# A change to a kernel

A Trainium2 kernel in raw Bass. Each change is traced through the code before it is run; then its result is given, and at the end why.

## The inputs

From the reference program:

~~~python
kernel_name = 'mk_adj_resnorm_d1_adj_r2_6e13eb'
_drawn_inputs = setup_inputs
def setup_inputs(seed: int=0):
    np.random.seed(seed)
    _w = jnp.asarray
    def _rec_inputs():
        import jax
        import jax.numpy as jnp
        _gk = jax.random.key(seed)
        x = -0.0002928 + 1 * jax.random.normal(jax.random.fold_in(_gk, 1), (4096, 256), jnp.float32)
        _a = jax.random.bernoulli(jax.random.fold_in(_gk, 2), 0.000976562, (4096, 4096))
        _a = jnp.logical_or(_a, jnp.swapaxes(_a, -1, -2))
        _a = jnp.logical_or(_a, jnp.eye(4096, dtype=bool))
        adj = _a.astype(jnp.int32)
        return (x, adj)
    x, adj = _rec_inputs()
    def _L0_gnn_setup():
        import jax, jax.numpy as jnp
        import numpy as np
        N = 4096
        IN_F = 256
        OUT_F = 256
        ALPHA = 0.2
        NEG_INF = -9000000000000000.0
        key = jax.random.key(seed)
        k1, k2, k3, k4, k5 = jax.random.split(key, 5)
        x = jax.random.normal(k1, (N, IN_F), dtype=jnp.float32)
        adj = jax.random.randint(k2, (N, N), 0, 2, dtype=jnp.int32)
        W = jax.random.normal(k3, (OUT_F, IN_F), dtype=jnp.float32) / np.sqrt(IN_F)
        a1 = jax.random.normal(k4, (OUT_F,), dtype=jnp.float32) / np.sqrt(2 * OUT_F)
        a2 = jax.random.normal(k5, (OUT_F,), dtype=jnp.float32) / np.sqrt(2 * OUT_F)
        return {'x': x, 'adj': adj, 'W': W, 'a1': a1, 'a2': a2}
    _L0_gnn_all = _L0_gnn_setup()
    _L0_gnn_in = {k: v for k, v in _L0_gnn_all.items() if k in ('W', 'a1', 'a2')}
    del _L0_gnn_all
    return {'x': x, 'adj': adj, 'L0_gnn_W': _L0_gnn_in['W'], 'L0_gnn_a1': _L0_gnn_in['a1'], 'L0_gnn_a2': _L0_gnn_in['a2']}
def setup_inputs(seed=0):
    import zlib
    import numpy as np
    out = dict(_drawn_inputs(seed))
    spreads = {}
    factors = {}
    for name, (base, spread) in spreads.items():
        noise = np.random.default_rng([zlib.crc32(name.encode()), seed]).standard_normal(out[name].shape)
        drawn = base * np.exp(spread * noise) if base else spread * noise
        out[name] = jnp.asarray(drawn.astype(out[name].dtype))
    for name, factor in factors.items():
        out[name] = (out[name] * factor).astype(out[name].dtype)
    return out
~~~

## The kernel

This version passes the check below.

~~~python
import concourse.bass as bass
from concourse import mybir
from contextlib import ExitStack
fp32 = mybir.dt.float32
fp16 = mybir.dt.float16
bf16 = mybir.dt.bfloat16
i32 = mybir.dt.int32
ALU = mybir.AluOpType
ACT = mybir.ActivationFunctionType
AX = mybir.AxisListType
P = 128
ALPHA = 0.2
R = 4.0
BIG = 2.0 ** 62
SHIFT = 10.0
EPS = 1e-5
HTOP = 2.0 ** 14
BANK = 512
PERIOD = 6
def gat_layer(nc, x, adj, W, a1, a2, out):
    N, F = x.shape
    NT = N // P
    KB = F // P
    NH = 2
    HC = N // NH
    NC = 4
    CC = N // NC
    CB = CC // P
    RC = 3
    HG = CC // F
    NG = NT // HG
    GC = HG * P
    TP = 2
    NP = NT // TP
    LOOPS = (NT - 3) // PERIOD
    PEELED = range(LOOPS * PERIOD + 1, NT)
    adj_v = adj.rearrange("(t p) (h c) -> t p h c", p=P, h=NH)
    x_v = x.rearrange("(t p) f -> p t f", p=P)
    out_v = out.rearrange("(t p) f -> t p f", p=P)
    ctx = ExitStack()
    with ctx:
        def sb(name, shape, dt):
            return ctx.enter_context(nc.sbuf_tensor(name, shape, dt))
        def sem(name):
            return ctx.enter_context(nc.semaphore(name))
        x_sb = sb("x_sb", [P, NT, F], fp32)
        h_hi = sb("h_hi", [P, NT, F], fp16)
        h_lo = sb("h_lo", [P, NT, F], fp16)
        d_row = sb("d_row", [P, N], fp32)
        s_col = sb("s_col", [P, NT], fp32)
        ident = sb("ident", [P, P], fp32)
        powers = sb("powers", [P, 2], fp32)
        w_sb = sb("w_sb", [P, KB, F], fp32)
        wT = sb("wT", [P, KB, F + 1], fp32)
        a12 = sb("a12", [P, KB, 2], fp32)
        a2_rep = sb("a2_rep", [P, KB, P], fp32)
        w2_rep = sb("w2_rep", [P, KB, P], fp32)
        xT = sb("xT", [P, KB, N], fp32)
        mags = sb("mags", [P, NG + 1], fp32)
        mag2 = sb("mag2", [P, 2], fp32)
        top2 = sb("top2", [P, 2], fp32)
        bound = sb("bound", [P, 1], fp32)
        pow2 = sb("pow2", [P, 1], fp32)
        rpow2 = sb("rpow2", [P, 1], fp32)
        sigma = sb("sigma", [P, 1], fp32)
        adj_sb = sb("adj_sb", [P, 2 * NH, HC], i32)
        w = sb("w", [P, 2, N], fp32)
        half_ring = RC * CC // 2
        e_hi = xT[:, 0, 0:half_ring].bitcast(fp16).rearrange("p (r c) -> p r c", r=RC)
        e_lo = xT[:, 1, 0:half_ring].bitcast(fp16).rearrange("p (r c) -> p r c", r=RC)
        wmax = sb("wmax", [P, 2, NH], fp32)
        negmax = sb("negmax", [P, 2], fp32)
        den = sb("den", [P, 3, NH], fp32)
        dsum = sb("dsum", [P, 2], fp32)
        rden = sb("rden", [P, 2], fp32)
        y = sb("y", [P, 2, F], fp32)
        ysum = sb("ysum", [P, 2], fp32)
        nmean = sb("nmean", [P, 2], fp32)
        ysq = sb("ysq", [P, 2], fp32)
        unused = sb("unused", [P, 2, F], fp32)
        veps = sb("veps", [P, 2], fp32)
        rstd = sb("rstd", [P, 2], fp32)
        o_sb = sb("o_sb", [P, 2, F], fp32)
        tp = [ctx.enter_context(nc.psum_tensor(f"tp{r}", [P, CC], fp32)) for r in range(RC)]
        acc = [ctx.enter_context(nc.psum_tensor(f"acc{r}", [P, BANK], fp32)) for r in range(2)]
        w_in = sem("w_in")
        a_in = sem("a_in")
        x_in = [sem(f"x_in{g}") for g in range(NG)]
        consts = sem("consts")
        const_step = sem("const_step")
        wT_ready = sem("wT_ready")
        wT_copied = sem("wT_copied")
        a2_ready = sem("a2_ready")
        w2_ready = sem("w2_ready")
        w2_copied = sem("w2_copied")
        xT_ready = sem("xT_ready")
        xT_even = sem("xT_even")
        xT_odd = sem("xT_odd")
        s_copied = sem("s_copied")
        drow_ready = sem("drow_ready")
        drow_copied = sem("drow_copied")
        mag_step = sem("mag_step")
        mag_ready = sem("mag_ready")
        top_ready = sem("top_ready")
        sigma_ready = sem("sigma_ready")
        h_ready = sem("h_ready")
        hhi_done = sem("hhi_done")
        hlo_done = sem("hlo_done")
        adj_in = [sem(f"adj_in{r}") for r in range(2 * NH)]
        u_done = sem("u_done")
        relu_done = sem("relu_done")
        v_done = sem("v_done")
        negmax_done = sem("negmax_done")
        exp_done = sem("exp_done")
        tp_done = sem("tp_done")
        hi_done = sem("hi_done")
        lo_done = sem("lo_done")
        prod_done = sem("prod_done")
        dsum_done = sem("dsum_done")
        rden_done = sem("rden_done")
        scaled_done = sem("scaled_done")
        sum_done = sem("sum_done")
        nmean_done = sem("nmean_done")
        square_done = sem("square_done")
        y_done = sem("y_done")
        veps_done = sem("veps_done")
        rstd_done = sem("rstd_done")
        norm_done = sem("norm_done")
        stored = [sem(f"stored{r}") for r in range(2)]
        block = ctx.enter_context(nc.Block())
        @block.sync
        def _(sp):
            sp.dma_start(w_sb[:], W.rearrange("(b p) k -> p b k", p=P)).then_inc(w_in, 16)
            with nc.allow_non_contiguous_dma(reason="2 x 256 numbers"):
                sp.dma_start(a12[:, :, 0], a1.rearrange("(b p) -> p b", p=P)).then_inc(a_in, 16)
                sp.dma_start(a12[:, :, 1], a2.rearrange("(b p) -> p b", p=P)).then_inc(a_in, 16)
            for g in range(NG):
                ts = slice(g * HG, (g + 1) * HG)
                sp.dma_start(x_sb[:, ts, :], x_v[:, ts, :]).then_inc(x_in[g], 16)
            def load(i, c, ring_used=True):
                for h in range(NH):
                    if ring_used:
                        sp.wait_ge(v_done, NH * PERIOD * i + NH * (c - 2) + h + 1)
                    r = NH * (c % 2) + h
                    sp.dma_start(adj_sb[:, r, :], adj_v[PERIOD * i + c, :, h, :]).then_inc(adj_in[r], 16)
            def store(i, c):
                sp.wait_ge(norm_done, PERIOD * i + c + 1)
                sp.dma_start(out_v[PERIOD * i + c, :, :], o_sb[:, c % 2, :]).then_inc(stored[c % 2], 16)
            LAG = 6
            for t in range(LAG):
                load(0, t, t >= 2)
            with sp.Fori(0, LOOPS) as i:
                for c in range(PERIOD):
                    load(i, c + LAG)
                    store(i, c)
            for t in range(PERIOD * LOOPS, NT):
                if t + LAG < NT:
                    load(0, t + LAG)
                store(0, t)
            for r in range(2):
                sp.wait_ge(stored[r], 16 * (NT // 2))
        @block.gpsimd
        def _(pool):
            nc.gpsimd.memset(ident[:], 0.0).then_inc(const_step, 1)
            pool.wait_ge(const_step, 1)
            nc.gpsimd.affine_select(out=ident[:], in_=ident[:], compare_op=ALU.not_equal, fill=1.0, base=0,
                                    pattern=[[-1, P]], channel_multiplier=1).then_inc(consts, 1)
            nc.gpsimd.memset(powers[:, 0:1], -1.0).then_inc(consts, 1)
            nc.gpsimd.memset(powers[:, 1:2], -0.5).then_inc(consts, 1)
            pool.wait_ge(mag_ready, 1)
            nc.gpsimd.partition_all_reduce(top2[:], mag2[:], P, bass.bass_isa.ReduceOp.max).then_inc(top_ready, 1)
            def inv_sum(i, c, ring_used=True):
                r = c % 2
                pool.wait_ge(exp_done, NH * PERIOD * i + NH * (c + 1))
                if ring_used:
                    pool.wait_ge(scaled_done, PERIOD * i + c - 1)
                nc.gpsimd.nop(nofuse=True)
                nc.gpsimd.tensor_scalar(dsum[:, r:r + 1], den[:, c % 3, 0:1], den[:, c % 3, 1:2], sigma[:, 0:1],
                                        ALU.add, ALU.mult).then_inc(dsum_done, 1)
                pool.wait_ge(dsum_done, PERIOD * i + c + 1)
                nc.gpsimd.tensor_tensor(rden[:, r:r + 1], dsum[:, r:r + 1], powers[:, 0:1],
                                        ALU.pow).then_inc(rden_done, 1)
            def add_x(i, c):
                r = c % 2
                pool.wait_ge(scaled_done, PERIOD * i + c + 1)
                nc.gpsimd.nop(nofuse=True)
                nc.gpsimd.tensor_tensor(y[:, r, :], y[:, r, :],
                                        x_sb[:, bass.ds(PERIOD * i + c, 1), :].rearrange("p t f -> p (t f)"),
                                        ALU.add).then_inc(y_done, 1)
            def minus_mean(i, c):
                r = c % 2
                pool.wait_ge(sum_done, PERIOD * i + c + 1)
                nc.gpsimd.nop(nofuse=True)
                nc.gpsimd.tensor_scalar(nmean[:, r:r + 1], ysum[:, r:r + 1], -1.0 / F, 0.0,
                                        ALU.mult, ALU.add).then_inc(nmean_done, 1)
            def normalise(i, c, ring_used=True):
                r = c % 2
                pool.wait_ge(square_done, PERIOD * i + c + 1)
                nc.gpsimd.nop(nofuse=True)
                nc.gpsimd.tensor_scalar(veps[:, r:r + 1], ysq[:, r:r + 1], 1.0 / F, EPS,
                                        ALU.mult, ALU.add).then_inc(veps_done, 1)
                pool.wait_ge(veps_done, PERIOD * i + c + 1)
                nc.gpsimd.tensor_tensor(rstd[:, r:r + 1], veps[:, r:r + 1], powers[:, 1:2],
                                        ALU.pow).then_inc(rstd_done, 1)
                pool.wait_ge(rstd_done, PERIOD * i + c + 1)
                if ring_used:
                    pool.wait_ge(stored[r], 16 * (PERIOD // 2) * i + 16 * (c // 2))
                nc.gpsimd.nop(nofuse=True)
                nc.gpsimd.tensor_scalar(o_sb[:, r, :], y[:, r, :], nmean[:, r:r + 1], rstd[:, r:r + 1],
                                        ALU.add, ALU.mult).then_inc(norm_done, 1)
            def tile(i, c):
                t = c if type(i) is int else None
                if t is None or t >= 2:
                    normalise(i, c - 2, t is None or t >= 4)
                if t is None or t < NT:
                    inv_sum(i, c, t is None or t >= 2)
                if t is None or 1 <= t <= NT:
                    add_x(i, c - 1)
                    minus_mean(i, c - 1)
            for t in range(4):
                tile(0, t)
            with pool.Fori(0, LOOPS) as i:
                for c in range(4, PERIOD + 4):
                    tile(i, c)
            for t in range(LOOPS * PERIOD + 4, NT + 2):
                tile(0, t)
        @block.scalar
        def _(act):
            def d_group(g):
                act.wait_ge(drow_ready, g + 1)
                nc.scalar.activation(d_row[:, g * GC:(g + 1) * GC], acc[g % 2][:, 0:GC], ACT.Copy,
                                     scale=(1 - ALPHA) / BIG).then_inc(drow_copied, 1)
            for g in range(NG):
                if g % 2:
                    act.wait_ge(xT_ready, g + 1)
                    nc.scalar.copy(xT[:, :, g * GC:(g + 1) * GC],
                                   tp[g % RC][:].rearrange("p (b n) -> p b n", b=KB)).then_inc(xT_odd, 1)
                if g >= 1:
                    d_group(g - 1)
            d_group(NG - 1)
            def relu(i, c, h, ring_used=True):
                if ring_used:
                    act.wait_ge(tp_done, NC * PERIOD * i + NC * (c - 2) + 2 * h + 2)
                    nc.scalar.nop(nofuse=True)
                nc.scalar.activation(w[:, c % 2, h * HC:(h + 1) * HC], d_row[:, h * HC:(h + 1) * HC], ACT.Relu,
                                     bias=s_col[:, bass.ds(PERIOD * i + c, 1)], scale=R).then_inc(relu_done, 1)
            def expo(i, c, h, ring_used=True):
                if h == 0:
                    act.wait_ge(negmax_done, PERIOD * i + c + 1)
                    if ring_used:
                        act.wait_ge(dsum_done, PERIOD * i + c - 2)
                v = w[:, c % 2, h * HC:(h + 1) * HC]
                nc.scalar.activation(v, v, ACT.Exp, bias=negmax[:, c % 2:c % 2 + 1], scale=BIG / R,
                                     accum_out=den[:, c % 3, h:h + 1]).then_inc(exp_done, 1)
            def high(i, c, k, ring_used=True):
                act.wait_ge(tp_done, NC * PERIOD * i + NC * c + k + 1)
                if ring_used:
                    act.wait_ge(prod_done, NC * PERIOD * i + NC * c + k - RC + 1)
                r = (NC * c + k + NP) % RC
                nc.scalar.copy(e_hi[:, r, :], tp[r][:]).then_inc(hi_done, 1)
            def scaled(i, c, ring_used=True):
                r = c % 2
                act.wait_ge(prod_done, NC * PERIOD * i + NC * (c + 1))
                act.wait_ge(rden_done, PERIOD * i + c + 1)
                if ring_used:
                    act.wait_ge(norm_done, PERIOD * i + c - 1)
                nc.scalar.activation(y[:, r, :], acc[r][:, 0:F], ACT.Copy, scale=rden[:, r:r + 1]
                                     ).then_inc(scaled_done, 1)
            def sum_y(i, c):
                r = c % 2
                act.wait_ge(y_done, PERIOD * i + c + 1)
                nc.scalar.activation(unused[:, 0, :], y[:, r, :], ACT.Copy,
                                     accum_out=ysum[:, r:r + 1]).then_inc(sum_done, 1)
            def square_y(i, c):
                r = c % 2
                act.wait_ge(nmean_done, PERIOD * i + c + 1)
                nc.scalar.activation(unused[:, 1, :], y[:, r, :], ACT.Square, bias=nmean[:, r:r + 1],
                                     accum_out=ysq[:, r:r + 1]).then_inc(square_done, 1)
            act.wait_ge(drow_copied, NG)
            act.wait_ge(sigma_ready, 1)
            for g in range(NP):
                act.wait_ge(h_ready, g + 1)
                hp = tp[g % RC][:].rearrange("p (t f) -> p t f", t=TP)[:, :, 0:F]
                nc.scalar.activation(h_hi[:, g * TP:(g + 1) * TP, :], hp, ACT.Copy, scale=sigma[:, 0:1]
                                     ).then_inc(hhi_done, 1)
                if g == 0:
                    act.wait_ge(s_copied, 1)
                if g < 4:
                    relu(0, g // 2, g % 2, False)
                if g == 8:
                    expo(0, 0, 0, False)
                if g == 10:
                    expo(0, 0, 1, False)
            def tile(i, c):
                t = c if type(i) is int else None
                high(i, c, 0, t != 0)
                if t is None or t + 2 < NT:
                    relu(i, c + 2, 0)
                if t is None or t >= 2:
                    square_y(i, c - 2)
                high(i, c, 1, t != 0)
                if t is None or t + 1 < NT:
                    expo(i, c + 1, 0, t is None or t >= 2)
                if t != 0:
                    scaled(i, c - 1, t is None or t >= 3)
                high(i, c, 2, t != 0)
                if t is None or t + 1 < NT:
                    expo(i, c + 1, 1)
                high(i, c, 3)
                if t is None or t + 2 < NT:
                    relu(i, c + 2, 1)
                if t != 0:
                    sum_y(i, c - 1)
            tile(0, 0)
            tile(0, 1)
            for t in range(2, PERIOD + 1):
                tile(0, t)
            with act.Fori(1, LOOPS) as i:
                for c in range(1, PERIOD + 1):
                    tile(i, c)
            for t in PEELED:
                tile(0, t)
            square_y(0, NT - 2)
            scaled(0, NT - 1)
            sum_y(0, NT - 1)
            square_y(0, NT - 1)
        @block.vector
        def _(dve):
            def magnitude(g):
                dve.wait_ge(x_in[g], 16)
                nc.vector.tensor_reduce(mags[:, g:g + 1], x_sb[:, g * HG:(g + 1) * HG, :], AX.XY, ALU.max,
                                        apply_absolute_value=True).then_inc(mag_step, 1)
            dve.wait_ge(a_in, 32)
            nc.vector.tensor_copy(a2_rep[:], a12[:, :, 1:2].broadcast_to([P, KB, P])).then_inc(a2_ready, 1)
            dve.wait_ge(wT_ready, 1)
            nc.vector.tensor_copy(wT[:, :, 0:F], tp[0][:, 0:KB * F].rearrange("p (b f) -> p b f", b=KB)
                                  ).then_inc(wT_copied, 1)
            nc.vector.tensor_copy(wT[:, :, F], tp[1][:, 0:KB]).then_inc(wT_copied, 1)
            dve.wait_ge(w2_ready, 1)
            nc.vector.tensor_copy(w2_rep[:], tp[1][:, BANK:BANK + KB * P].rearrange("p (b m) -> p b m", b=KB)
                                  ).then_inc(w2_copied, 1)
            for g in range(NG):
                if g % 2 == 0:
                    dve.wait_ge(xT_ready, g + 1)
                    nc.vector.tensor_copy(xT[:, :, g * GC:(g + 1) * GC],
                                          tp[g % RC][:].rearrange("p (b n) -> p b n", b=KB)
                                          ).then_inc(xT_even, 1)
                magnitude(g)
            nc.vector.tensor_reduce(mag2[:, 1:2], w_sb[:], AX.XY, ALU.max,
                                    apply_absolute_value=True).then_inc(mag_step, 1)
            dve.wait_ge(mag_step, NG + 1)
            nc.vector.tensor_reduce(mag2[:, 0:1], mags[:, 0:NG], AX.X, ALU.max).then_inc(mag_ready, 1)
            dve.wait_ge(top_ready, 1)
            nc.vector.tensor_scalar(bound[:], top2[:, 0:1], top2[:, 1:2], float(F), ALU.mult, ALU.mult
                                    ).then_inc(mag_step, 1)
            dve.wait_ge(mag_step, NG + 2)
            nc.vector.tensor_scalar(rpow2[:], bound[:], 1e-30, None, ALU.max).then_inc(mag_step, 1)
            dve.wait_ge(mag_step, NG + 3)
            nc.vector.tensor_scalar(pow2[:].bitcast(i32), rpow2[:].bitcast(i32), 0x7F800000, None,
                                    ALU.bitwise_and).then_inc(mag_step, 1)
            dve.wait_ge(mag_step, NG + 4)
            nc.vector.reciprocal(rpow2[:], pow2[:]).then_inc(mag_step, 1)
            dve.wait_ge(mag_step, NG + 5)
            nc.vector.tensor_scalar(sigma[:], rpow2[:], HTOP, None, ALU.mult).then_inc(sigma_ready, 1)
            def edges(i, c, h):
                r = NH * (c % 2) + h
                dve.wait_ge(adj_in[r], 16 * (PERIOD // 2) * i + 16 * (c // 2 + 1))
                nc.vector.scalar_tensor_tensor(
                    out=adj_sb[:, r, :].bitcast(fp32), in0=adj_sb[:, r, :], scalar=0.0,
                    in1=d_row[:, h * HC:(h + 1) * HC], op0=ALU.is_equal, op1=ALU.subtract).then_inc(u_done, 1)
            def scores(i, c, h):
                r = NH * (c % 2) + h
                dve.wait_ge(u_done, NH * PERIOD * i + NH * c + h + 1)
                dve.wait_ge(relu_done, NH * PERIOD * i + NH * c + h + 1)
                if h:
                    dve.wait_ge(v_done, NH * PERIOD * i + NH * c + h)
                nc.vector.nop(nofuse=True)
                v = w[:, c % 2, h * HC:(h + 1) * HC]
                nc.vector.tensor_tensor_reduce(
                    out=v, in0=v, in1=adj_sb[:, r, :].bitcast(fp32), scale=1.0,
                    scalar=(wmax[:, c % 2, h - 1:h] if h else -3e38), op0=ALU.subtract, op1=ALU.max,
                    accum_out=wmax[:, c % 2, h:h + 1]).then_inc(v_done, 1)
            def row_max(i, c, ring_used=True):
                dve.wait_ge(v_done, NH * PERIOD * i + NH * (c + 1))
                if ring_used:
                    dve.wait_ge(exp_done, NH * PERIOD * i + NH * (c - 1))
                nc.vector.tensor_scalar(negmax[:, c % 2:c % 2 + 1], wmax[:, c % 2, NH - 1:NH], -BIG / R, SHIFT,
                                        ALU.mult, ALU.add).then_inc(negmax_done, 1)
            def low(i, c, k):
                dve.wait_ge(hi_done, NC * PERIOD * i + NC * c + k + 1)
                r = (NC * c + k + NP) % RC
                nc.vector.tensor_tensor(e_lo[:, r, :], tp[r][:], e_hi[:, r, :], ALU.subtract
                                        ).then_inc(lo_done, 1)
            dve.wait_ge(drow_copied, NG)
            for g in range(NP):
                dve.wait_ge(hhi_done, g + 1)
                hs = tp[g % RC][:].rearrange("p (t f) -> p t f", t=TP)
                nc.vector.tensor_scalar(s_col[:, g * TP:(g + 1) * TP], hs[:, :, F], R * (1 - ALPHA) / BIG, None,
                                        ALU.mult).then_inc(s_copied, 1)
                nc.vector.scalar_tensor_tensor(
                    out=h_lo[:, g * TP:(g + 1) * TP, :], in0=hs[:, :, 0:F], scalar=sigma[:, 0:1],
                    in1=h_hi[:, g * TP:(g + 1) * TP, :], op0=ALU.mult, op1=ALU.subtract).then_inc(hlo_done, 1)
                if g == 0:
                    edges(0, 0, 0)
                elif g == 2:
                    scores(0, 0, 0)
                elif g == 3:
                    edges(0, 0, 1)
                elif g == 5:
                    scores(0, 0, 1)
                    row_max(0, 0, False)
                elif g == 8:
                    edges(0, 1, 0)
                elif g == 10:
                    scores(0, 1, 0)
                elif g == 12:
                    edges(0, 1, 1)
            def tile(i, c):
                t = c if type(i) is int else None
                low(i, c, 0)
                if t is None or t + 1 < NT:
                    scores(i, c + 1, 1)
                    row_max(i, c + 1, t is None or t >= 1)
                low(i, c, 1)
                if t is None or t + 2 < NT:
                    edges(i, c + 2, 0)
                low(i, c, 2)
                if t is None or t + 2 < NT:
                    scores(i, c + 2, 0)
                low(i, c, 3)
                if t is None or t + 2 < NT:
                    edges(i, c + 2, 1)
            for t in range(PERIOD + 1):
                tile(0, t)
            with dve.Fori(1, LOOPS) as i:
                for c in range(1, PERIOD + 1):
                    tile(i, c)
            for t in PEELED:
                tile(0, t)
        @block.tensor
        def _(pe):
            pe.wait_ge(consts, 1)
            pe.wait_ge(w_in, 16)
            pe.wait_ge(a_in, 32)
            for b in range(KB):
                for fb in range(KB):
                    nc.tensor.matmul(tp[1][:, b:b + 1], w_sb[:, fb, b * P:(b + 1) * P], a12[:, fb, 0:1],
                                     start=(fb == 0), stop=(fb == KB - 1))
            for b in range(KB):
                for fb in range(KB):
                    last = nc.tensor.transpose(tp[0][:, b * F + fb * P:b * F + (fb + 1) * P],
                                               w_sb[:, fb, b * P:(b + 1) * P], ident[:])
            last.then_inc(wT_ready, 1)
            pe.wait_ge(a2_ready, 1)
            for b in range(KB):
                for fb in range(KB):
                    last = nc.tensor.matmul(tp[1][:, BANK + b * P:BANK + (b + 1) * P],
                                            w_sb[:, fb, b * P:(b + 1) * P], a2_rep[:, fb, :],
                                            start=(fb == 0), stop=(fb == KB - 1))
            last.then_inc(w2_ready, 1)
            def d_group(g):
                pe.wait_ge(xT_odd if g % 2 else xT_even, g // 2 + 1)
                if g >= 2:
                    pe.wait_ge(drow_copied, g - 1)
                for b in range(KB):
                    last = nc.tensor.matmul(acc[g % 2][:, 0:GC], w2_rep[:, b, :], xT[:, b, g * GC:(g + 1) * GC],
                                            start=(b == 0), stop=(b == KB - 1))
                last.then_inc(drow_ready, 1)
            for g in range(NG):
                pe.wait_ge(x_in[g], 16)
                if g == 0:
                    pe.wait_ge(wT_copied, 2)
                if g == 1:
                    pe.wait_ge(w2_copied, 1)
                if g >= RC:
                    before = g - RC
                    pe.wait_ge(xT_odd if before % 2 else xT_even, before // 2 + 1)
                for b in range(KB):
                    for u in range(HG):
                        last = nc.tensor.transpose(tp[g % RC][:, (b * HG + u) * P:(b * HG + u + 1) * P],
                                                   x_sb[:, g * HG + u, b * P:(b + 1) * P], ident[:])
                last.then_inc(xT_ready, 1)
                if g >= 1:
                    d_group(g - 1)
            d_group(NG - 1)
            for g in range(NP):
                if g >= RC:
                    pe.wait_ge(hlo_done, g - RC + 1)
                for u in range(TP):
                    t = g * TP + u
                    for b in range(KB):
                        last = nc.tensor.matmul(tp[g % RC][:, u * BANK:u * BANK + F + 1],
                                                xT[:, b, t * P:(t + 1) * P], wT[:, b, :],
                                                start=(b == 0), stop=(b == KB - 1))
                last.then_inc(h_ready, 1)
            def flip(i, c, k, ring_used=True):
                if k % 2 == 0:
                    pe.wait_ge(exp_done, NH * PERIOD * i + NH * c + k // 2 + 1)
                if ring_used:
                    pe.wait_ge(lo_done, NC * PERIOD * i + NC * c + k - RC + 1)
                r = (NC * c + k + NP) % RC
                for b in range(CB):
                    j = k * CB + b
                    last = nc.tensor.transpose(tp[r][:, b * P:(b + 1) * P], w[:, c % 2, j * P:(j + 1) * P], ident[:])
                last.then_inc(tp_done, 1)
            def product(i, c, k, ring_used=True):
                r = (NC * c + k + NP) % RC
                sums = acc[c % 2][:, 0:F]
                if k == 0 and ring_used:
                    pe.wait_ge(scaled_done, PERIOD * i + c - 1)
                pe.wait_ge(lo_done, NC * PERIOD * i + NC * c + k + 1)
                for b in range(CB):
                    j = k * CB + b
                    hi = e_hi[:, r, b * P:(b + 1) * P]
                    nc.tensor.matmul(sums, hi, h_hi[:, j, :], start=(j == 0), stop=False)
                    nc.tensor.matmul(sums, hi, h_lo[:, j, :], start=False, stop=False)
                    last = nc.tensor.matmul(sums, e_lo[:, r, b * P:(b + 1) * P], h_hi[:, j, :],
                                            start=False, stop=(j == NT - 1))
                last.then_inc(prod_done, 1)
            def tile(i, c):
                t = c if type(i) is int else None
                for k in range(NC):
                    if k + 2 < NC:
                        flip(i, c, k + 2, t != 0 or k + 2 >= RC)
                    elif t is None or t + 1 < NT:
                        flip(i, c + 1, k + 2 - NC)
                    product(i, c, k, t is None or t >= 2)
            for k in range(2):
                pe.wait_ge(hlo_done, NP - RC + 1 + k)
                flip(0, 0, k, False)
            pe.wait_ge(hlo_done, NP)
            for t in range(PERIOD + 1):
                tile(0, t)
            with pe.Fori(1, LOOPS) as i:
                for c in range(1, PERIOD + 1):
                    tile(i, c)
            for t in PEELED:
                tile(0, t)
_INS = ['x', 'adj', 'L0_gnn_W', 'L0_gnn_a1', 'L0_gnn_a2']
def kernel(**inputs):
    import numpy as _np
    import concourse.bacc as _bacc
    from concourse import mybir as _mybir
    from concourse.bass_utils import run_bass_kernel_spmd as _run
    nc = _bacc.Bacc("TRN2", target_bir_lowering=False, num_devices=1)
    arrays, args = {}, []
    for name in _INS:
        a = _np.ascontiguousarray(inputs[name])
        arrays[f"in_{name}_dram"] = a
        args.append(nc.dram_tensor(f"in_{name}_dram", a.shape, _mybir.dt.from_np(a.dtype), kind="ExternalInput").ap())
    shape = inputs['x'].shape
    out = nc.dram_tensor("out_0_dram", shape, _mybir.dt.float32, kind="ExternalOutput").ap()
    gat_layer(nc, *args, out)
    r = _run(nc, [arrays], core_ids=[0])
    return r.results[0]["out_0_dram"]
~~~

## The check

Each version is built for the chip and then run in the instruction-level simulator with its race detector on. The run must end, and the outputs must be finite and agree with the reference within bounds. A version can fail by a data race, a semaphore race, a deadlock, NaN or inf, wrong values, a read of memory that it has not written, or a refusal by the build. The simulator fills memory that was never written with NaN and refuses most reads of bytes that still belong to an earlier tile.

## Change 1, to the kernel above

~~~diff
--- before.py
+++ after.py
@@ -3,7 +3,6 @@
 from contextlib import ExitStack
 fp32 = mybir.dt.float32
 fp16 = mybir.dt.float16
-bf16 = mybir.dt.bfloat16
 i32 = mybir.dt.int32
 ALU = mybir.AluOpType
 ACT = mybir.ActivationFunctionType
@@ -17,7 +16,7 @@
 HTOP = 2.0 ** 14
 BANK = 512
 PERIOD = 6
-def gat_layer(nc, x, adj, W, a1, a2, out):
+def gat_layer(nc, x, adj, W, a1, a2, identity, out):
     N, F = x.shape
     NT = N // P
     KB = F // P
@@ -54,14 +53,18 @@
         wT = sb("wT", [P, KB, F + 1], fp32)
         a12 = sb("a12", [P, KB, 2], fp32)
         a2_rep = sb("a2_rep", [P, KB, P], fp32)
-        w2_rep = sb("w2_rep", [P, KB, P], fp32)
+        w2_row = sb("w2_row", [P, F], fp32)
+        d_terms = sb("d_terms", [P, F], fp32)
+        d_col = sb("d_col", [P, NT], fp32)
         xT = sb("xT", [P, KB, N], fp32)
-        mags = sb("mags", [P, NG + 1], fp32)
+        mags = sb("mags", [P, NG], fp32)
         mag2 = sb("mag2", [P, 2], fp32)
-        top2 = sb("top2", [P, 2], fp32)
-        bound = sb("bound", [P, 1], fp32)
-        pow2 = sb("pow2", [P, 1], fp32)
-        rpow2 = sb("rpow2", [P, 1], fp32)
+        top2 = sb("top2", [1, 2], fp32)
+        bound = sb("bound", [1, 1], fp32)
+        pow2 = sb("pow2", [1, 1], fp32)
+        rpow2 = sb("rpow2", [1, 1], fp32)
+        sigma1 = sb("sigma1", [1, 1], fp32)
+        ones = sb("ones", [1, P], fp32)
         sigma = sb("sigma", [P, 1], fp32)
         adj_sb = sb("adj_sb", [P, 2 * NH, HC], i32)
         w = sb("w", [P, 2, N], fp32)
@@ -86,24 +89,27 @@
         w_in = sem("w_in")
         a_in = sem("a_in")
         x_in = [sem(f"x_in{g}") for g in range(NG)]
+        ident_in = sem("ident_in")
         consts = sem("consts")
-        const_step = sem("const_step")
-        wT_ready = sem("wT_ready")
-        wT_copied = sem("wT_copied")
         a2_ready = sem("a2_ready")
         w2_ready = sem("w2_ready")
         w2_copied = sem("w2_copied")
+        wT_ready = sem("wT_ready")
+        wT_copied = sem("wT_copied")
         xT_ready = sem("xT_ready")
-        xT_even = sem("xT_even")
-        xT_odd = sem("xT_odd")
-        s_copied = sem("s_copied")
+        xT_copied = sem("xT_copied")
+        dcol_done = sem("dcol_done")
         drow_ready = sem("drow_ready")
         drow_copied = sem("drow_copied")
         mag_step = sem("mag_step")
         mag_ready = sem("mag_ready")
-        top_ready = sem("top_ready")
+        magT_ready = sem("magT_ready")
+        top_step = sem("top_step")
+        sigma1_ready = sem("sigma1_ready")
+        sigma_spread = sem("sigma_spread")
         sigma_ready = sem("sigma_ready")
         h_ready = sem("h_ready")
+        s_copied = sem("s_copied")
         hhi_done = sem("hhi_done")
         hlo_done = sem("hlo_done")
         adj_in = [sem(f"adj_in{r}") for r in range(2 * NH)]
@@ -131,6 +137,7 @@
         @block.sync
         def _(sp):
             sp.dma_start(w_sb[:], W.rearrange("(b p) k -> p b k", p=P)).then_inc(w_in, 16)
+            sp.dma_start(ident[:], identity).then_inc(ident_in, 16)
             with nc.allow_non_contiguous_dma(reason="2 x 256 numbers"):
                 sp.dma_start(a12[:, :, 0], a1.rearrange("(b p) -> p b", p=P)).then_inc(a_in, 16)
                 sp.dma_start(a12[:, :, 1], a2.rearrange("(b p) -> p b", p=P)).then_inc(a_in, 16)
@@ -161,14 +168,9 @@
                 sp.wait_ge(stored[r], 16 * (NT // 2))
         @block.gpsimd
         def _(pool):
-            nc.gpsimd.memset(ident[:], 0.0).then_inc(const_step, 1)
-            pool.wait_ge(const_step, 1)
-            nc.gpsimd.affine_select(out=ident[:], in_=ident[:], compare_op=ALU.not_equal, fill=1.0, base=0,
-                                    pattern=[[-1, P]], channel_multiplier=1).then_inc(consts, 1)
+            nc.gpsimd.memset(ones[:], 1.0).then_inc(consts, 1)
             nc.gpsimd.memset(powers[:, 0:1], -1.0).then_inc(consts, 1)
             nc.gpsimd.memset(powers[:, 1:2], -0.5).then_inc(consts, 1)
-            pool.wait_ge(mag_ready, 1)
-            nc.gpsimd.partition_all_reduce(top2[:], mag2[:], P, bass.bass_isa.ReduceOp.max).then_inc(top_ready, 1)
             def inv_sum(i, c, ring_used=True):
                 r = c % 2
                 pool.wait_ge(exp_done, NH * PERIOD * i + NH * (c + 1))
@@ -226,18 +228,18 @@
                 tile(0, t)
         @block.scalar
         def _(act):
-            def d_group(g):
+            act.wait_ge(wT_ready, 1)
+            nc.scalar.copy(wT[:, :, 0:F], acc[1][:, 0:KB * F].rearrange("p (b f) -> p b f", b=KB)
+                           ).then_inc(wT_copied, 1)
+            nc.scalar.copy(wT[:, :, F], acc[0][:, F:F + KB]).then_inc(wT_copied, 1)
+            for g in range(NG):
+                act.wait_ge(xT_ready, g + 1)
+                nc.scalar.copy(xT[:, :, g * GC:(g + 1) * GC],
+                               tp[g % RC][:].rearrange("p (b n) -> p b n", b=KB)).then_inc(xT_copied, 1)
+            for g in range(NG):
                 act.wait_ge(drow_ready, g + 1)
                 nc.scalar.activation(d_row[:, g * GC:(g + 1) * GC], acc[g % 2][:, 0:GC], ACT.Copy,
                                      scale=(1 - ALPHA) / BIG).then_inc(drow_copied, 1)
-            for g in range(NG):
-                if g % 2:
-                    act.wait_ge(xT_ready, g + 1)
-                    nc.scalar.copy(xT[:, :, g * GC:(g + 1) * GC],
-                                   tp[g % RC][:].rearrange("p (b n) -> p b n", b=KB)).then_inc(xT_odd, 1)
-                if g >= 1:
-                    d_group(g - 1)
-            d_group(NG - 1)
             def relu(i, c, h, ring_used=True):
                 if ring_used:
                     act.wait_ge(tp_done, NC * PERIOD * i + NC * (c - 2) + 2 * h + 2)
@@ -277,19 +279,19 @@
                 nc.scalar.activation(unused[:, 1, :], y[:, r, :], ACT.Square, bias=nmean[:, r:r + 1],
                                      accum_out=ysq[:, r:r + 1]).then_inc(square_done, 1)
             act.wait_ge(drow_copied, NG)
+            act.wait_ge(s_copied, 1)
+            relu(0, 0, 0, False)
             act.wait_ge(sigma_ready, 1)
             for g in range(NP):
                 act.wait_ge(h_ready, g + 1)
                 hp = tp[g % RC][:].rearrange("p (t f) -> p t f", t=TP)[:, :, 0:F]
                 nc.scalar.activation(h_hi[:, g * TP:(g + 1) * TP, :], hp, ACT.Copy, scale=sigma[:, 0:1]
                                      ).then_inc(hhi_done, 1)
-                if g == 0:
-                    act.wait_ge(s_copied, 1)
-                if g < 4:
-                    relu(0, g // 2, g % 2, False)
-                if g == 8:
+                if g in (1, 3, 5):
+                    relu(0, (g + 1) // 4, (g + 1) // 2 % 2, False)
+                if g == 9:
                     expo(0, 0, 0, False)
-                if g == 10:
+                if g == 11:
                     expo(0, 0, 1, False)
             def tile(i, c):
                 t = c if type(i) is int else None
@@ -326,42 +328,48 @@
             square_y(0, NT - 1)
         @block.vector
         def _(dve):
-            def magnitude(g):
+            dve.wait_ge(a_in, 32)
+            nc.vector.tensor_copy(a2_rep[:], a12[:, :, 1:2].broadcast_to([P, KB, P])).then_inc(a2_ready, 1)
+            dve.wait_ge(w_in, 16)
+            nc.vector.tensor_reduce(mag2[:, 1:2], w_sb[:], AX.XY, ALU.max,
+                                    apply_absolute_value=True).then_inc(mag_step, 1)
+            dve.wait_ge(w2_ready, 1)
+            nc.vector.tensor_copy(w2_row[:], acc[0][:, 0:F]).then_inc(w2_copied, 1)
+            dve.wait_ge(w2_copied, 1)
+            for g in range(NG):
                 dve.wait_ge(x_in[g], 16)
+                for t in range(g * HG, (g + 1) * HG):
+                    last = nc.vector.tensor_tensor_reduce(
+                        out=d_terms[:], in0=x_sb[:, t, :], in1=w2_row[:], scale=1.0, scalar=0.0,
+                        op0=ALU.mult, op1=ALU.add, accum_out=d_col[:, t:t + 1])
+                last.then_inc(dcol_done, 1)
                 nc.vector.tensor_reduce(mags[:, g:g + 1], x_sb[:, g * HG:(g + 1) * HG, :], AX.XY, ALU.max,
                                         apply_absolute_value=True).then_inc(mag_step, 1)
-            dve.wait_ge(a_in, 32)
-            nc.vector.tensor_copy(a2_rep[:], a12[:, :, 1:2].broadcast_to([P, KB, P])).then_inc(a2_ready, 1)
-            dve.wait_ge(wT_ready, 1)
-            nc.vector.tensor_copy(wT[:, :, 0:F], tp[0][:, 0:KB * F].rearrange("p (b f) -> p b f", b=KB)
-                                  ).then_inc(wT_copied, 1)
-            nc.vector.tensor_copy(wT[:, :, F], tp[1][:, 0:KB]).then_inc(wT_copied, 1)
-            dve.wait_ge(w2_ready, 1)
-            nc.vector.tensor_copy(w2_rep[:], tp[1][:, BANK:BANK + KB * P].rearrange("p (b m) -> p b m", b=KB)
-                                  ).then_inc(w2_copied, 1)
-            for g in range(NG):
-                if g % 2 == 0:
-                    dve.wait_ge(xT_ready, g + 1)
-                    nc.vector.tensor_copy(xT[:, :, g * GC:(g + 1) * GC],
-                                          tp[g % RC][:].rearrange("p (b n) -> p b n", b=KB)
-                                          ).then_inc(xT_even, 1)
-                magnitude(g)
-            nc.vector.tensor_reduce(mag2[:, 1:2], w_sb[:], AX.XY, ALU.max,
-                                    apply_absolute_value=True).then_inc(mag_step, 1)
             dve.wait_ge(mag_step, NG + 1)
-            nc.vector.tensor_reduce(mag2[:, 0:1], mags[:, 0:NG], AX.X, ALU.max).then_inc(mag_ready, 1)
-            dve.wait_ge(top_ready, 1)
+            nc.vector.tensor_reduce(mag2[:, 0:1], mags[:], AX.X, ALU.max).then_inc(mag_ready, 1)
+            def s_columns(g):
+                dve.wait_ge(h_ready, g + 1)
+                hs = tp[g % RC][:].rearrange("p (t f) -> p t f", t=TP)[:, :, F]
+                nc.vector.tensor_scalar(s_col[:, g * TP:(g + 1) * TP], hs, R * (1 - ALPHA) / BIG, None,
+                                        ALU.mult).then_inc(s_copied, 1)
+            s_columns(0)
+            dve.wait_ge(magT_ready, 1)
+            nc.vector.tensor_reduce(top2[:], tp[2][0:1, 0:2 * P].rearrange("o (m p) -> o m p", m=2), AX.X,
+                                    ALU.max).then_inc(top_step, 1)
+            dve.wait_ge(top_step, 1)
             nc.vector.tensor_scalar(bound[:], top2[:, 0:1], top2[:, 1:2], float(F), ALU.mult, ALU.mult
-                                    ).then_inc(mag_step, 1)
-            dve.wait_ge(mag_step, NG + 2)
-            nc.vector.tensor_scalar(rpow2[:], bound[:], 1e-30, None, ALU.max).then_inc(mag_step, 1)
-            dve.wait_ge(mag_step, NG + 3)
+                                    ).then_inc(top_step, 1)
+            dve.wait_ge(top_step, 2)
+            nc.vector.tensor_scalar(rpow2[:], bound[:], 1e-30, None, ALU.max).then_inc(top_step, 1)
+            dve.wait_ge(top_step, 3)
             nc.vector.tensor_scalar(pow2[:].bitcast(i32), rpow2[:].bitcast(i32), 0x7F800000, None,
-                                    ALU.bitwise_and).then_inc(mag_step, 1)
-            dve.wait_ge(mag_step, NG + 4)
-            nc.vector.reciprocal(rpow2[:], pow2[:]).then_inc(mag_step, 1)
-            dve.wait_ge(mag_step, NG + 5)
-            nc.vector.tensor_scalar(sigma[:], rpow2[:], HTOP, None, ALU.mult).then_inc(sigma_ready, 1)
+                                    ALU.bitwise_and).then_inc(top_step, 1)
+            dve.wait_ge(top_step, 4)
+            nc.vector.reciprocal(rpow2[:], pow2[:]).then_inc(top_step, 1)
+            dve.wait_ge(top_step, 5)
+            nc.vector.tensor_scalar(sigma1[:], rpow2[:], HTOP, None, ALU.mult).then_inc(sigma1_ready, 1)
+            dve.wait_ge(sigma_spread, 1)
+            nc.vector.tensor_copy(sigma[:], tp[2][:, BANK:BANK + 1]).then_inc(sigma_ready, 1)
             def edges(i, c, h):
                 r = NH * (c % 2) + h
                 dve.wait_ge(adj_in[r], 16 * (PERIOD // 2) * i + 16 * (c // 2 + 1))
@@ -391,18 +399,19 @@
                 r = (NC * c + k + NP) % RC
                 nc.vector.tensor_tensor(e_lo[:, r, :], tp[r][:], e_hi[:, r, :], ALU.subtract
                                         ).then_inc(lo_done, 1)
+            dve.wait_ge(drow_copied, NG // NH)
+            edges(0, 0, 0)
             dve.wait_ge(drow_copied, NG)
+            dve.wait_ge(sigma_ready, 1)
             for g in range(NP):
+                if g:
+                    s_columns(g)
                 dve.wait_ge(hhi_done, g + 1)
-                hs = tp[g % RC][:].rearrange("p (t f) -> p t f", t=TP)
-                nc.vector.tensor_scalar(s_col[:, g * TP:(g + 1) * TP], hs[:, :, F], R * (1 - ALPHA) / BIG, None,
-                                        ALU.mult).then_inc(s_copied, 1)
                 nc.vector.scalar_tensor_tensor(
-                    out=h_lo[:, g * TP:(g + 1) * TP, :], in0=hs[:, :, 0:F], scalar=sigma[:, 0:1],
+                    out=h_lo[:, g * TP:(g + 1) * TP, :],
+                    in0=tp[g % RC][:].rearrange("p (t f) -> p t f", t=TP)[:, :, 0:F], scalar=sigma[:, 0:1],
                     in1=h_hi[:, g * TP:(g + 1) * TP, :], op0=ALU.mult, op1=ALU.subtract).then_inc(hlo_done, 1)
-                if g == 0:
-                    edges(0, 0, 0)
-                elif g == 2:
+                if g == 1:
                     scores(0, 0, 0)
                 elif g == 3:
                     edges(0, 0, 1)
@@ -439,53 +448,32 @@
                 tile(0, t)
         @block.tensor
         def _(pe):
-            pe.wait_ge(consts, 1)
             pe.wait_ge(w_in, 16)
-            pe.wait_ge(a_in, 32)
+            pe.wait_ge(a2_ready, 1)
+            for fb in range(KB):
+                last = nc.tensor.matmul(acc[0][:, 0:F], a2_rep[:, fb, :], w_sb[:, fb, :],
+                                        start=(fb == 0), stop=(fb == KB - 1))
+            last.then_inc(w2_ready, 1)
             for b in range(KB):
                 for fb in range(KB):
-                    nc.tensor.matmul(tp[1][:, b:b + 1], w_sb[:, fb, b * P:(b + 1) * P], a12[:, fb, 0:1],
-                                     start=(fb == 0), stop=(fb == KB - 1))
+                    nc.tensor.matmul(acc[0][:, F + b:F + b + 1], w_sb[:, fb, b * P:(b + 1) * P],
+                                     a12[:, fb, 0:1], start=(fb == 0), stop=(fb == KB - 1))
+            pe.wait_ge(ident_in, 16)
             for b in range(KB):
                 for fb in range(KB):
-                    last = nc.tensor.transpose(tp[0][:, b * F + fb * P:b * F + (fb + 1) * P],
+                    last = nc.tensor.transpose(acc[1][:, b * F + fb * P:b * F + (fb + 1) * P],
                                                w_sb[:, fb, b * P:(b + 1) * P], ident[:])
             last.then_inc(wT_ready, 1)
-            pe.wait_ge(a2_ready, 1)
-            for b in range(KB):
-                for fb in range(KB):
-                    last = nc.tensor.matmul(tp[1][:, BANK + b * P:BANK + (b + 1) * P],
-                                            w_sb[:, fb, b * P:(b + 1) * P], a2_rep[:, fb, :],
-                                            start=(fb == 0), stop=(fb == KB - 1))
-            last.then_inc(w2_ready, 1)
-            def d_group(g):
-                pe.wait_ge(xT_odd if g % 2 else xT_even, g // 2 + 1)
-                if g >= 2:
-                    pe.wait_ge(drow_copied, g - 1)
-                for b in range(KB):
-                    last = nc.tensor.matmul(acc[g % 2][:, 0:GC], w2_rep[:, b, :], xT[:, b, g * GC:(g + 1) * GC],
-                                            start=(b == 0), stop=(b == KB - 1))
-                last.then_inc(drow_ready, 1)
             for g in range(NG):
                 pe.wait_ge(x_in[g], 16)
-                if g == 0:
-                    pe.wait_ge(wT_copied, 2)
-                if g == 1:
-                    pe.wait_ge(w2_copied, 1)
                 if g >= RC:
-                    before = g - RC
-                    pe.wait_ge(xT_odd if before % 2 else xT_even, before // 2 + 1)
+                    pe.wait_ge(xT_copied, g - RC + 1)
                 for b in range(KB):
                     for u in range(HG):
                         last = nc.tensor.transpose(tp[g % RC][:, (b * HG + u) * P:(b * HG + u + 1) * P],
                                                    x_sb[:, g * HG + u, b * P:(b + 1) * P], ident[:])
                 last.then_inc(xT_ready, 1)
-                if g >= 1:
-                    d_group(g - 1)
-            d_group(NG - 1)
-            for g in range(NP):
-                if g >= RC:
-                    pe.wait_ge(hlo_done, g - RC + 1)
+            def h_pair(g):
                 for u in range(TP):
                     t = g * TP + u
                     for b in range(KB):
@@ -493,6 +481,34 @@
                                                 xT[:, b, t * P:(t + 1) * P], wT[:, b, :],
                                                 start=(b == 0), stop=(b == KB - 1))
                 last.then_inc(h_ready, 1)
+            pe.wait_ge(wT_copied, 2)
+            pe.wait_ge(w2_copied, 1)
+            pe.wait_ge(xT_copied, NG - 1)
+            h_pair(0)
+            pe.wait_ge(xT_copied, NG)
+            h_pair(1)
+            for g in range(NG):
+                pe.wait_ge(dcol_done, g + 1)
+                if g >= 2:
+                    pe.wait_ge(drow_copied, g - 1)
+                for u in range(HG):
+                    last = nc.tensor.matmul(acc[g % 2][:, u * P:(u + 1) * P],
+                                            d_col[:, g * HG + u:g * HG + u + 1].broadcast_to([P, P]), ident[:],
+                                            start=True, stop=True)
+                last.then_inc(drow_ready, 1)
+            pe.wait_ge(mag_ready, 1)
+            for m in range(2):
+                last = nc.tensor.transpose(tp[2][0:1, m * P:(m + 1) * P], mag2[:, m:m + 1], ident[:])
+            last.then_inc(magT_ready, 1)
+            pe.wait_ge(consts, 1)
+            pe.wait_ge(sigma1_ready, 1)
+            nc.tensor.matmul(tp[2][:, BANK:BANK + 1], ones[:], sigma1[:], start=True, stop=True
+                             ).then_inc(sigma_spread, 1)
+            pe.wait_ge(sigma_ready, 1)
+            for g in range(2, NP):
+                if g >= RC:
+                    pe.wait_ge(hlo_done, g - RC + 1)
+                h_pair(g)
             def flip(i, c, k, ring_used=True):
                 if k % 2 == 0:
                     pe.wait_ge(exp_done, NH * PERIOD * i + NH * c + k // 2 + 1)
@@ -550,6 +566,9 @@
         args.append(nc.dram_tensor(f"in_{name}_dram", a.shape, _mybir.dt.from_np(a.dtype), kind="ExternalInput").ap())
     shape = inputs['x'].shape
     out = nc.dram_tensor("out_0_dram", shape, _mybir.dt.float32, kind="ExternalOutput").ap()
+    identity = _np.eye(128, dtype=_np.float32)
+    arrays["in_identity_dram"] = identity
+    args.append(nc.dram_tensor("in_identity_dram", identity.shape, _mybir.dt.float32, kind="ExternalInput").ap())
     gat_layer(nc, *args, out)
     r = _run(nc, [arrays], core_ids=[0])
     return r.results[0]["out_0_dram"]
~~~

### Trace

1. Hunks in order.
- `bf16` is dropped and `identity` becomes an argument.
- SBUF: `w2_rep` gives way to `w2_row`, `d_terms`, `d_col`. `mags` loses a column. `top2`, `bound`, `pow2`, `rpow2` shrink to one partition. `sigma1` and `ones` are new.
- Semaphores: `ident_in`, `xT_copied`, `dcol_done`, `magT_ready`, `top_step`, `sigma1_ready`, `sigma_spread` are new. `const_step`, `xT_even`, `xT_odd`, `top_ready` go.
- sync: a DMA into `ident`. gpsimd: `ones` memset; the identity build and the all-reduce leave.
- scalar: reads `acc[1]`, `acc[0][:, F:F+KB]` into `wT`, copies all `xT` groups, then all `d_row` groups; the early `relu`/`expo` move.
- vector: `w2_row` from `acc[0][:, 0:F]`, `d_col` by multiply-reduce, `s_columns`, the sigma chain through `tp[2]`.
- tensor: w2, w1 and wT products in `acc`, transposes, `h_pair`, `d_col` spread, magnitude transposes, sigma spread.
- driver: a numpy identity is appended to the arguments.

2. Sizes: N=4096, F=256, NT=32, KB=2, CC=1024, HG=4, NG=8, GC=512, NP=16, RC=3. Each `tp` is 4 KiB, two banks; each `acc` is 2 KiB, exactly one bank. Three `tp` and two `acc` use all 8. SBUF grows by about 1.6 KiB over a total near 190 KiB, below the roughly 208 KiB usable.

3. Arguments: `args` holds x, adj, W, a1, a2, and then identity; `gat_layer(nc, *args, out)` matches the new signature. `ident` is filled by DMA and PE waits `ident_in` at 16 before the first transpose. Later uses are on the same queue after it.

4. Is the w2 arithmetic right? `matmul(acc[0][:, 0:F], a2_rep[:, fb, :], w_sb[:, fb, :])` gives, on every partition, the sum over f of a2[f]·W[f,k]. `w2_row` holds that, `d_col[:, t]` is its dot product with a row of x, and `d_col` broadcast as stationary against `ident` gives out[m,n]=d[n]. The values are right. For g=0 the columns are 0..511; for g=7 they are 3584..4095. The stationary step of 0 stays within a partition.

5. Bank use of the first products. PE issues the two w2 matmuls, `last.then_inc(w2_ready, 1)`, and then, with no wait, `nc.tensor.matmul(acc[0][:, F + b:F + b + 1], ...)` four times. DVE does `dve.wait_ge(w2_ready, 1)` and `tensor_copy(w2_row[:], acc[0][:, 0:F])`. Is there anything that holds the w1 matmuls back until that copy ends? The next PE wait is `ident_in`, after them. `w2_copied` is waited by PE only before `h_pair(0)`. So nothing orders the PE writes at columns 256..257 with the DVE read of columns 0..255. Both lie in the one 2 KiB bank of `acc[0]`, on all four quadrants. The Trainium skill's page on PSUM says two engines on one bank and quadrant at once collide, even at disjoint columns, raise an error and can give the reader wrong data; guarding goes by bank. The semaphore that releases DVE comes at the exact moment at which PE goes on to those four small matmuls. The old code had w1 in the first bank of `tp[1]` and w2 in the second, at `BANK`, so this overlap is new.

6. Do the `has_written` bits matter there? The `start` of the w1 groups clears bits of the bank but leaves data; the w2 group is complete, so its values stand. This is no value fault.

7. Further use of `acc[0]`: ACT waits `wT_ready` and reads `acc[0][:, F:F + KB]`, unordered with the DVE copy of the same bank too, a read against a read. The skill counts this as a collision as well. The `d_row` matmuls that overwrite `acc[0]` come after `wT_copied` 2 and `w2_copied` 1.

8. `s_columns(g)` for g≥1 waits only `h_ready` g+1, as does the ACT activation that reads `hp` of the same `tp[g % RC]`. DVE reads column 256 of each of the two banks while ACT reads columns 0..255 of both. Formerly the DVE read followed `hhi_done`. For g=0, ACT waits `s_copied` 1 first, so that trip is ordered; g=1..15 are not. A second bank overlap, read against read.

9. `tp` reuse. `h_pair(0)` writes `tp[0]` (last transpose group 6) after `xT_copied` 7. `h_pair(1)` writes `tp[1]` (group 7) after 8. Magnitude transposes use `tp[2]`, whose last group was 5, already copied. The sigma matmul writes the second bank of `tp[2]`, while `top2` reads the first and finishes before `sigma1_ready`. `h_pair(2)` follows `sigma_ready`. `h_pair(3)` waits `hlo_done` 1. All are ordered.

10. Magnitude chain: `mag_step` reaches 1+8=9=NG+1, then `mag_ready`. Both columns of `mag2` are written. A [128,1] input transposes to [1,128]. `top_step` runs 1..5 with a wait at each link. `ones` is the first `consts` increment, and the K=1 product spreads `sigma1` to 128 partitions. Sound.

11. Consecutive multiply-reduces overwrite `d_terms` on DVE with no wait. It is never read, and the ordered write stream of one engine leaves no consumer at risk. `w2_row` is read after `w2_copied` 1 on the same engine, which closes the same-engine read-after-write that the skill's VectorE page warns of.

12. Deadlock? DVE needs `h_ready` 1, which needs `xT_copied` 7 from ACT, which needs only PE transposes. `magT_ready` comes after eight spreads, each fed by `dcol_done` (already complete) and, for g of 2 and up, by `drow_copied` from ACT. ACT then waits `s_copied` 1, issued before `magT_ready`. Early relus: g=1→(0,1), g=3→(1,0), g=5→(1,1), before the scores that need them at DVE g=5, 10 and the later tile. `edges(0,0,0)` needs `drow_copied` 4, columns 0..2047. No cycle.

13. Weighing: values, counts and space hold. The first fault met is step 5, a PE write and a DVE read in the bank of `acc[0]` with no ordering, followed by steps 7 and 8. Doubt remains over whether the detector works by bank for disjoint columns. The forecast is a race by PSUM bank conflict.

Verdict before the run: it fails with a data race (chance of passing: 36 in 100).

### Result

The version failed with a data race.

~~~text
PsumBankConflict: PSUM bank conflict (core 0): DVE READ(acc0) and the earlier PE WRITE(acc0) both use PSUM bank 6, partitions 0-31, and nothing orders them: the earlier instruction is PE instruction #6 and engine DVE is only synchronized with PE instructions through #2.
Prior Instruction I-2142 :  PE Matmult out=[dt.float32@acc0_set+257:[[512, 128], [1, 1]]] in=[dt.float32@a12_set+2:[[4, 128], [1, 1]], dt.float32@w_sb_set+384:[[512, 128], [1, 128]]] start_tensor_calc=False stop_tensor_calc=True tile_size=(128, 128) tile_position=(0, 0) 
Current Instruction I-1423 : DVE TensorCopy wait:S[w2_ready]>=1 out=[dt.float32@w2_row_set:[[256, 128], [1, 256]]] in=[dt.float32@acc0_set:[[512, 128], [1, 256]]]  update:S[w2_copied]++1
~~~

## Trying a fix

Step 5 found it: PE #6 is the last w1 matmul, at `acc0_set+257`, while the `w2_row` copy knows PE only through #2, the second w2 matmul. PE must wait for `w2_copied`, which also orders step 7's reads; step 8's unordered reads need `hhi_done` first.

~~~diff
--- before.py
+++ after.py
@@ -405,7 +405,7 @@
             dve.wait_ge(sigma_ready, 1)
             for g in range(NP):
+                dve.wait_ge(hhi_done, g + 1)
                 if g:
                     s_columns(g)
-                dve.wait_ge(hhi_done, g + 1)
                 nc.vector.scalar_tensor_tensor(
                     out=h_lo[:, g * TP:(g + 1) * TP, :],
@@ -455,4 +455,5 @@
                                         start=(fb == 0), stop=(fb == KB - 1))
             last.then_inc(w2_ready, 1)
+            pe.wait_ge(w2_copied, 1)
             for b in range(KB):
                 for fb in range(KB):
~~~

The w1 matmuls now follow the DVE copy, and ACT reads `acc[0]` only after `wT_ready`, hence later still. The copy needs only the w2 matmuls, so no cycle forms. `s_columns` for g of 1 and up follows the ACT read and still precedes `hlo_done`; the early relus need only columns 0 and 1. No count changes. The remaining risk is a hidden second fault, such as the repeated writes of `d_terms` or an operand refusal. Chance of passing: 84 in 100.

The patched version failed with a data race.

~~~text
RaceCondition: Single-core race (core 0)
WRITE(d_terms) without proper synchronization with prior op WRITE(d_terms) which is DVE instruction #4, but this WRITE is only synchronized with DVE instructions through #3.
Prior Instruction I-1426 : DVE TENSOR_TENSOR_REDUCE wait:S[x_in0]>=16 out=[dt.float32@d_terms_set:[[256, 128], [1, 256]], dt.float32@d_col_set:[[32, 128], [1, 1]]] in=[dt.float32@x_sb_set:[[8192, 128], [1, 256]], dt.float32@w2_row_set:[[256, 128], [1, 256]], 0, 1] isa_opcode=174 verify=True op_name=TENSOR_TENSOR_REDUCE rd1_en=True subdim=0 shape=CustomDveShape.TTSS imm2=0.0 row=1 perf_max=0 stateful=False 
[cut]
~~~

### A second try, on top of the first

The first fault is gone; the run now stops at one it hid, which step 11 judged harmless. DVE #4 is I-1426, the first multiply-reduce, held by `x_in0`. The message's head says the next write of `d_terms` is synchronized only through #3; its own instruction line is cut, so it is likely the reduce for t=1. All 32 reduces write the whole of `d_terms` with no wait on the one before, and `last.then_inc(dcol_done, 1)` signals only every fourth. The change's new loop over t brought this in. A repair has to order each write after the previous one, within a group and across groups. Counting every reduce in `dcol_done` supplies that and keeps one scratch row; PE must then wait for `HG * (g + 1)`. The remaining DVE rewrite of this setup, `rpow2`, already waits on `top_step`.

~~~diff
--- before.py
+++ after.py
@@ -340,8 +340,9 @@
                 dve.wait_ge(x_in[g], 16)
                 for t in range(g * HG, (g + 1) * HG):
-                    last = nc.vector.tensor_tensor_reduce(
+                    if t:
+                        dve.wait_ge(dcol_done, t)
+                    nc.vector.tensor_tensor_reduce(
                         out=d_terms[:], in0=x_sb[:, t, :], in1=w2_row[:], scale=1.0, scalar=0.0,
-                        op0=ALU.mult, op1=ALU.add, accum_out=d_col[:, t:t + 1])
-                last.then_inc(dcol_done, 1)
+                        op0=ALU.mult, op1=ALU.add, accum_out=d_col[:, t:t + 1]).then_inc(dcol_done, 1)
                 nc.vector.tensor_reduce(mags[:, g:g + 1], x_sb[:, g * HG:(g + 1) * HG, :], AX.XY, ALU.max,
                                         apply_absolute_value=True).then_inc(mag_step, 1)
@@ -490,5 +491,5 @@
             h_pair(1)
             for g in range(NG):
-                pe.wait_ge(dcol_done, g + 1)
+                pe.wait_ge(dcol_done, HG * (g + 1))
                 if g >= 2:
                     pe.wait_ge(drow_copied, g - 1)
~~~

Before the reduce for t, exactly t increments have been issued, so `wait_ge(dcol_done, t)` orders it after the previous one and cannot stall forever. PE waits for 4, 8, up to 32, which equals NT, so each group's four columns are complete. DVE's later increments follow those counted. Space is unchanged. A third hidden fault in the sigma chain or the first h pairs is the remaining risk; the recount of their waits found none. Chance of passing: 85 in 100.

The patched version passed the check.

The run confirms that both reported faults are gone; the patched version was not run on a chip. The patch orders both pairs of accesses. The waits between the reduces change no value that an output uses; they give the check the order that it asks for. "PE must wait for `w2_copied`" is too strong: a separate bank would also do. "A repair has to order each write" is too strong as well: a scratch row of its own for each reduce would also remove the overwrite. The t=1 reading was a guess at a left-out line. No run tested the `hhi_done` hunk alone.

## Why change 1 failed

The deciding rule stands in the Trainium skill's PSUM page: two engines may not use one bank and quadrant at once, even at disjoint columns. Before the change, w1 lay in the first bank of `tp[1]` and w2 in the second, and the DVE reads of column 256 followed `hhi_done`. A chip is at risk too: the page reports an error status and wrong data for colliding readers whenever the accesses overlap, which here depends on timing.

The second fault's rule comes from the message itself: a DVE write over an earlier DVE write needs a proven order, even where nobody reads the bytes. DVE's program order did not count as that proof. The old `magnitude(g)` filled its own column of `mags`, and the setup had no scratch row that successive instructions overwrote.

The trace in hindsight. The forecast of a PSUM bank conflict was right, and step 5 decided it. The result settles the doubt in step 13: the checker works by bank for disjoint columns. No run reported the read against read of step 7 or of step 8; the patched version orders both, the first through `wT_ready`, the second by waiting for `hhi_done` before `s_columns(g)`. Step 11 judged the `d_terms` overwrites by the write stream of one engine and by the lack of a reader. The second run refused them, so that judgement did not hold for the check, although no output depends on the row's contents.

To carry over. When a change packs a second matmul result into a PSUM bank, check that any two accesses to one bank and quadrant from different engines are ordered, reads against reads included and even at disjoint columns. Check as well that successive DVE writes to one scratch row are ordered by a wait or an explicit drain, even with no reader, or give each write its own row.
